# A change to a kernel

A Trainium2 kernel in raw Bass. Each change is traced through the code before it is run; then its result is given, and at the end why.

## The inputs

From the reference program:

~~~python
kernel_name = 'mk_seq_preln_d1_jaxref_r4_f5af25'
~~~

The reference program's inputs, by name, type and shape:

~~~text
L0_attn_x: float32 [4, 1024, 256]
L0_attn_w_qkv: float32 [256, 3072]
L0_attn_w_conv: float32 [16, 1, 13, 1]
L0_attn_w_fc: float32 [1024, 256]
L0_attn_b_fc: float32 [256]
L0_ffn_router_w: float32 [8, 256]
L0_ffn_w_gate: float32 [8, 512, 256]
L0_ffn_w_up: float32 [8, 512, 256]
L0_ffn_w_down: float32 [8, 256, 512]
~~~

## The kernel

This version passes the check below. Parts that the changes do not touch are left out, as marked.

~~~python
import math
from contextlib import ExitStack
import concourse.bass as bass
from concourse import mybir
F32 = mybir.dt.float32
I32 = mybir.dt.int32
U32 = mybir.dt.uint32
ALU = mybir.AluOpType
ACT = mybir.ActivationFunctionType
AX = mybir.AxisListType.X
P = 128
B, N, D = 4, 1024, 256
H, DH, M = 16, 64, 64
INNER = H * DH
J = H // 2
KD = D // P
RT = N // P
ITERS = 6
TAPS = 13
HALO = TAPS // 2
TO = P - 2 * HALO
CT = -(-N // TO)
LAST = N - (CT - 1) * TO
PADN = (CT - 1) * TO + P
NQ = B * J
EPS = 1e-5
E, F = 8, 512
JITTER2 = 0.02
TOK = B * N
REGION = TOK + P
ZROW = E * REGION
NTILE = (2 * TOK + E * (P - 1)) // P + 1
NTILE += -NTILE % 4
ROW = D + 4
QT = B * CT
RSQRT_MAGIC = float(0x5F3759DF)
BIG = 3.0e38
G = 3
STARTED = (
    "a_x_used", "c1_sim", "c1_ut", "c2_sim", "c2_x1_0", "c2_x1_1", "c2_conv", "x1n_out0",
    "x1n_out1", "c2_x1tp", "a_xnt_out", "a_lm", "c1_tp", "c1_v3mm", "c2_y", "c2_lgmm",
    "a_xn_out", "a_tp",
    "c1_exp", "c2_a1", "c2_x1n", "x1_out0", "x1_out1", "a_xnt",
    "c1_e3b", "c1_e3a", "c1_utb", "c1_v3", "i_zt", "c2_sub", "c2_cvt", "c2_lg", "d_free",
)
class Chain:
    def __init__(self, eng, sem):
        self.eng, self.sem, self.base, self.n = eng, sem, 0, 0
    def step(self, ins):
        ins.then_inc(self.sem, 1)
        self.n += 1
    def sync(self):
        self.eng.wait_ge(self.sem, self.base + self.n)
    def link(self, ins):
        self.step(ins)
        self.sync()
    def enter(self, i, per_turn):
        self.start, self.per_turn, self.n0 = self.base + self.n, per_turn, self.n
        self.base, self.n = self.start + i * per_turn, 0
    def leave(self, turns):
        assert self.n == self.per_turn, (self.n, self.per_turn)
        self.base, self.n = self.start + turns * self.per_turn, 0
def layer(nc, x, w_qkv, wq_t, wk_t, conv_band, w_fc, b_fc, router_t, w_gu, w_down, out):
    with ExitStack() as ctx:
        def sb(name, words):
            return ctx.enter_context(nc.sbuf_tensor(name, [P, words], F32))
        def sem(name):
            return ctx.enter_context(nc.semaphore(name))
        def dram(name, shape):
            return nc.dram_tensor(name, shape, F32, kind="Internal").ap()
# ... lines 71 to 75 left out
        def at(start, words):
            return mem[:, start:start + words]
        SQ = NQ * P
# ... lines 79 to 92 left out
        xr = at(o, 2 * D).rearrange("p (u c) -> p u c", u=2)
        x1 = at(o + 2 * D, 2 * D).rearrange("p (u c) -> p u c", u=2)
        x1n = at(o + 4 * D, 2 * D).rearrange("p (u c) -> p u c", u=2)
        bfc = at(o + 6 * D, D)
        o += J * D
# ... lines 98 to 104 left out
        def routing(*dims):
            nonlocal ro
            words = math.prod(dims)
            ro += words
            names = "abc"[:len(dims)]
            return at(ro - words, words).rearrange(f"p ({' '.join(names)}) -> p {' '.join(names)}",
                                                   **dict(zip(names[1:], dims[1:])))
# ... lines 112 to 137 left out
        def take(words):
            nonlocal o
            o += words
            return at(o - words, words)
# ... lines 142 to 162 left out
        zz = small[:, 192:200]
        mv2 = small[:, 200:204].rearrange("p (u c) -> p u c", u=2)
        st2 = small[:, 204:216].rearrange("p (u c) -> p u c", u=2)
        rs2 = small[:, 216:218]
        tm2 = small[:, 218:220]
        nmx = small[:, 220:222]
# ... lines 169 to 180 left out
        ps = ctx.enter_context(nc.psum_tensor("ps", [P, 8 * 512], F32))
        def bank(i, n=1):
            return ps[:, i * 512:(i + n) * 512]
        S = {}
        def s(name):
            if name not in S:
                S[name] = sem(name)
            return S[name]
        def use2(b, t):
            return ((CT + 1 - t % 2) // 2) * b + t // 2 + 1
        def group(b, t):
            return CT // G * b + t // G + 1
        def wait_alone(eng, name, count):
            eng.wait_ge(s(name), count)
            eng.sem_inc(s("passed"), 1)
        def x_loads(b, t):
            return 16 * (2 * group(b, t) + 2 * b + (2 if t // G == CT // G - 1 else 0))
        def c2_batches(eng, step, steps, ch=None, links=0):
            def body(b, first, last):
                def tile(op, k, t):
                    if t >= k:
                        if not last:
                            op(b, t - k)
                    elif not first:
                        op(b - 1, CT + t - k)
                for t in range(steps if last else CT):
                    step(b, t, lambda op, k: tile(op, k, t), first, last)
            body(0, True, False)
            with eng.Fori(1, B) as b:
                if ch:
                    ch.enter(b - 1, links)
                body(b, False, False)
                if ch:
                    ch.leave(B - 1)
            body(B, False, True)
        block = ctx.enter_context(nc.Block())
        x_t = x.rearrange("b (t p) c -> b p t c", p=P)
        @block.sync
        def _(sp):
            for name in STARTED:
# ... lines 221 to 251 left out
            def down_weights(half):
                es = slice(4 * half, 4 * half + 4)
                sp.dma_start(w_d_s[:, es], w_down[es].rearrange("e p f c -> p e f c")).then_inc(s("wd_in"), 16)
            def dispatch_rows(b, t):
                wait_alone(sp, "d_free", 1 + group(b, t) - 1)
                for i in (t + 1, t + 2):
                    wait_alone(sp, f"x1n_out{i % 2}", 1 + 16 * use2(b, i))
                full = G if t + G < CT else G - 1
                for c in range(2):
                    sp.dma_start(xd[0:TO, 0:full, c, 0:D],
                                 x1n_d[b, TO * t:TO * (t + full), :].rearrange("(v p) c -> p v c", v=full))\
                      .then_inc(s("d_x_in"), 16)
                    if full < G:
                        sp.dma_start(xd[0:LAST, full, c, 0:D], x1n_d[b, TO * (t + full):N, :]).then_inc(s("d_x_in"), 16)
            def batch_columns(b, t):
                sp.wait_ge(s("c2_sim"), 1 + CT * b)
                sp.dma_start(xnt, xnt_d[b].rearrange("p (k n) -> p k n", k=KD)).then_inc(s("c2_xnt_in"), 16)
            def residual_rows(b, t):
                rows, u = (TO if t < CT - 1 else LAST), t % 2
                sp.wait_ge(s(f"c2_x1_{u}"), 1 + use2(b, t) - 1)
                sp.dma_start(xr[0:rows, u], x[b, TO * t:TO * t + rows, :]).then_inc(s(f"c2_xr_in{u}"), 16)
            def c2_loads(b, t, tile, first, last):
                if t == 0 and not first:
                    tile(batch_columns, 0)
                if last and t == 0:
                    sp.wait_ge(s("c2_g1mm"), KD * B)
                    down_weights(1)
                tile(residual_rows, 2)
                if t % G == 0:
                    tile(dispatch_rows, CT)
                if last and t == 2:
                    sp.wait_ge(s("c2_y"), 1 + QT)
                    down_weights(0)
            c2_batches(sp, c2_loads, CT)
            sp.wait_ge(s("d_tab"), 1)
            for e in range(E):
# ... lines 288 to 292 left out
            def expert_rows(i, first):
                for v in range(4):
                    if not first:
                        sp.wait_ge(s(f"m_sc{v}"), 16 * i)
                    r = sp.value_load(t_row[0:1, bass.ds(4 * i + v, 1)].bitcast(I32), min_val=0, max_val=ZROW)
                    sp.dma_start(xs[:, v], xs_d[bass.ds(r, P), :]).then_inc(s(f"m_xs_in{v}"), 16)
# ... lines 299 to 304 left out
        def _(pool):
            ch = Chain(pool, s("pool_chain"))
            ch.link(pool.memset(ident[:, :], 0.0))
            ch.link(pool.affine_select(out=ident[:, :], in_=ident[:, :], compare_op=ALU.not_equal, fill=1.0,
                                       base=0, pattern=[[-1, P]], channel_multiplier=1))
            for eye, c in ((eye7, 7.0), (eye15, 15.0), (eye13, 13.0 / 4)):
                ch.link(pool.tensor_scalar(eye, ident[:, :], c, 0.0, ALU.mult, ALU.add))
            ch.link(pool.memset(ones[:, :], 1.0))
            ch.link(pool.memset(validf[:, :], 1.0))
            ch.link(pool.affine_select(out=tri[:, :], in_=ones[:, :], compare_op=ALU.is_gt, fill=0.0,
                                       base=0, pattern=[[1, P]], channel_multiplier=-1))
            ch.link(pool.affine_select(out=validf[:, 0:1], in_=validf[:, 0:1], compare_op=ALU.is_ge, fill=0.0,
                                       base=-HALO, pattern=[[0, 1]], channel_multiplier=1))
            ch.link(pool.affine_select(out=validf[:, 1:2], in_=validf[:, 1:2], compare_op=ALU.is_ge, fill=0.0,
                                       base=LAST + HALO - 1, pattern=[[0, 1]], channel_multiplier=-1))
            ch.link(pool.affine_select(out=validf[:, 2:3], in_=validf[:, 2:3], compare_op=ALU.is_ge, fill=0.0,
                                       base=TO - 1, pattern=[[0, 1]], channel_multiplier=-1))
            ch.link(pool.affine_select(out=validf[:, 3:4], in_=validf[:, 3:4], compare_op=ALU.is_ge, fill=0.0,
                                       base=LAST - 1, pattern=[[0, 1]], channel_multiplier=-1))
            ch.link(pool.memset(shift[:, :], 0.0))
            ch.link(pool.affine_select(out=shift[:, :], in_=shift[:, :], compare_op=ALU.not_equal, fill=1.0,
                                       base=-HALO, pattern=[[-1, TO]], channel_multiplier=1))
            ch.link(pool.iota(ecol.bitcast(I32), pattern=[[1, E]], base=-E, channel_multiplier=0))
            ch.link(pool.iota(ebase.bitcast(I32), pattern=[[REGION, E]], base=0, channel_multiplier=0))
            ch.link(pool.iota(t_tau[:, :].bitcast(I32), pattern=[[1, NTILE]], base=0, channel_multiplier=0))
            ch.link(pool.iota(tokid.bitcast(I32), pattern=[[TO, CT], [0, 2]], base=0, channel_multiplier=1))
            ch.link(pool.memset(pad[:, :], 0.0))
            ch.link(pool.iota(pad[:, D + 1:D + 2].bitcast(I32), pattern=[[0, 1]], base=2 * TOK, channel_multiplier=1))
            ch.link(pool.memset(xnt[:, :, 0:HALO], 0.0))
            ch.link(pool.memset(xnt[:, :, HALO + N:PADN], 0.0))
            ch.link(pool.memset(q_bd[0:64, :, :, 64:128], 0.0))
            ch.link(pool.memset(q_bd[64:128, :, :, 0:64], 0.0))
            ch.link(pool.memset(k_bd[0:64, :, :, 64:128], 0.0))
            ch.link(pool.memset(k_bd[64:128, :, :, 0:64], 0.0))
            ch.link(pool.memset(v3[0:64, :, :, 64:128], 0.0))
            ch.sync()
            pool.memset(v3[64:128, :, :, 0:64], 0.0).then_inc(s("consts"), 1)
            pool.wait_ge(s("a_x_used"), 1 + B)
            ch.link(pool.memset(zt[0:64, :, 64:128], 0.0))
            ch.sync()
            pool.memset(zt[64:128, :, 0:64], 0.0).then_inc(s("zt_zero"), 1)
            pool.wait_ge(s("b_k_act"), J)
            pool.wait_ge(s("b_k_dve"), J)
            pool.tensor_copy(k_st[0:64], k_bd[0:64, :, :, 0:64]).then_inc(s("b_kst"), 1)
            pool.tensor_copy(k_st[64:128], k_bd[64:128, :, :, 64:128]).then_inc(s("b_kst"), 1)
            pool.wait_ge(s("b_sums"), 2)
            pool.partition_all_reduce(zz[:, 2:4], zz[:, 0:2], P, bass.bass_isa.ReduceOp.max).then_inc(s("b_gmax"), 1)
            pool.wait_ge(s("band_in"), 16)
            pool.tensor_tensor(band, band, shift[:, :].unsqueeze(1).to_broadcast([P, H, TO]), ALU.add)\
                .then_inc(s("band_ok"), 1)
            pool.wait_ge(s("bfc_in"), 16)
            def norm_rows(b, t):
                rows, u, q = (TO if t < CT - 1 else LAST), t % 2, CT * b + t
                pool.wait_ge(s("c2_guess"), q + 1)
                v, r, w = zz[:, 4 + u:5 + u], rs2[:, u:u + 1], tm2[:, u:u + 1]
                for n in range(3):
                    ch.link(pool.tensor_tensor(w, r, r, ALU.mult))
                    ch.step(pool.tensor_tensor(w, w, v, ALU.mult))
                    wait_alone(pool, "pool_chain", ch.base + ch.n)
                    ch.link(pool.tensor_scalar(w, w, -0.5, 1.5, ALU.mult, ALU.add))
                    ch.step(pool.tensor_tensor(r, r, w, ALU.mult))
                    ch.sync()
                pool.wait_ge(s(f"x1n_out{u}"), 1 + 16 * (use2(b, t) - 1))
                wait_alone(pool, "c2_x1tp", 1 + (q - 1 if t >= 1 else CT * b))
                pool.tensor_scalar(x1n[0:rows, u], x1[0:rows, u], mv2[0:rows, u, 0:1], rs2[0:rows, u:u + 1],
                                   ALU.subtract, ALU.mult).then_inc(s("c2_x1n"), 1)
            def add_bias(b, t):
                rows, u = (TO if t < CT - 1 else LAST), t % 2
                pool.wait_ge(s(f"c2_xr_in{u}"), 16 * use2(b, t))
                pool.tensor_tensor(xr[0:rows, u], xr[0:rows, u], bfc[0:rows], ALU.add).then_inc(s("c2_xrb"), 1)
            def weigh(b, t):
                u, q = t % 2, CT * b + t
                pool.wait_ge(s("c2_rinv"), q + 1)
                pool.wait_ge(s("c2_conv"), 1 + (q - 1 if t >= 1 else CT * b))
                pool.tensor_tensor(a1[:, u], ex[:, u].rearrange("p (h c) -> p h c", h=H),
                                   ri[:, 16 * u:16 * u + 16].unsqueeze(2).to_broadcast([P, H, M]),
                                   ALU.mult).then_inc(s("c2_a1"), 1)
            def scatter(b, t):
                rows = TO if t < CT - 1 else LAST
                for c in range(2):
                    pool.indirect_dma_start(
                        out=xs_d, out_offset=bass.IndirectOffsetOnAxis(ap=idx[0:rows, t % G, c:c + 1].bitcast(U32), axis=0),
                        in_=xd[0:rows, t % G, c], in_offset=None).then_inc(s("d_sc"), 16)
            def scatter_two(b, t):
                pool.wait_ge(s("d_x_in"), x_loads(b, t))
                wait_alone(pool, "d_meta", group(b, t))
                scatter(b, t - 1)
                scatter(b, t)
            def scatter_last(b, t):
                scatter(b, t)
                pool.wait_ge(s("d_sc"), 32 * G * group(b, t))
                pool.sem_inc(s("d_free"), 1)
            def c2_pool(b, t, tile, first, last):
                tile(weigh, 0)
                tile(add_bias, 2)
                tile(norm_rows, 3)
                if t % G == G - 2:
                    tile(scatter_two, CT)
                if t % G == G - 1:
                    tile(scatter_last, CT)
            c2_batches(pool, c2_pool, CT, ch, 12 * CT)
            for u in range(2):
                pool.wait_ge(s(f"x1_out{u}"), 1 + 16 * use2(B - 1, CT - 2 + (CT - u) % 2))
            def add_rows(i, first):
                for v in range(4):
                    if v > 0:
                        pool.wait_ge(s(f"m_sc{v - 1}"), 16 * (i + 1))
                    elif not first:
                        pool.wait_ge(s("m_sc3"), 16 * i)
                    wait_alone(pool, "m_y", 4 * i + v + 1)
                    pool.indirect_dma_start(
                        out=out_rows, out_offset=bass.IndirectOffsetOnAxis(ap=xs[:, v, D + 1:D + 2].bitcast(U32), axis=0),
                        in_=ys[:, v], in_offset=None, bounds_check=TOK - 1, oob_is_err=False,
                        compute_op=ALU.add).then_inc(s(f"m_sc{v}"), 16)
            out_rows = out.rearrange("b n c -> (b n) c")
            add_rows(0, True)
            with pool.Fori(1, NTILE // 4) as i:
                add_rows(i, False)
        @block.scalar
        def _(act):
            act.wait_ge(s("consts"), 1)
            with act.Fori(0, B) as b:
                act.wait_ge(s("a_xnt_out"), 1 + 16 * b)
                act.wait_ge(s("a_lm"), 1 + KD * b)
                for g in range(4):
                    half, k = g // 2, g % 2
                    act.wait_ge(s("a_tp"), 1 + 4 * b + g + 1)
                    act.activation(xnt[:, k, HALO + 512 * half:HALO + 512 * half + 512], bank(2 * k + half),
                                   ACT.Copy).then_inc(s("a_xnt"), 1)
            for j in range(J):
                act.wait_ge(s("b_lm"), 2 * j + 1)
                act.activation(q_bd[0:64, j, :, 0:64], bank(2 * j % 8)[0:64, 0:B * M].rearrange("p (b m) -> p b m", b=B),
                               ACT.Copy, scale=DH ** -0.5 / (N // M)).then_inc(s("b_q_act"), 1)
                act.wait_ge(s("b_lm"), 2 * j + 2)
                act.activation(k_bd[0:64, j, :, 0:64], bank((2 * j + 1) % 8)[0:64, 0:B * M].rearrange("p (b m) -> p b m", b=B),
                               ACT.Copy, scale=1.0 / (N // M)).then_inc(s("b_k_act"), 1)
            for g in range(B):
                act.wait_ge(s("b_sub"), g + 1)
                act.activation(sm2[:, J * g:J * g + J], sm2[:, J * g:J * g + J], ACT.Exp).then_inc(s("b_exp"), 1)
            for g in range(4):
                act.wait_ge(s("b_at_tp"), 2 * g + 1)
                act.activation(att[:, 8 * g:8 * g + 4], bank(2 * g).rearrange("p (q c) -> p q c", q=4),
                               ACT.Copy).then_inc(s("b_at_act"), 1)
            def c1_tail(b, j):
                q = J * b + j
                act.wait_ge(s("c1_ut"), 1 + q + 1)
                act.wait_ge(s("c1_v3mm"), 1 + q)
                act.activation(utb, bank(6)[:, 0:KD * P].rearrange("p (k c) -> p k c", k=KD), ACT.Copy)\
                   .then_inc(s("c1_utb"), 1)
            with act.Fori(0, B) as b:
                for k in range(KD):
                    act.wait_ge(s("c1_g3mm"), 2 * b + k + 1)
# ... lines 457 to 485 left out
            def store_rows(b, t):
                rows, u, q = (TO if t < CT - 1 else LAST), t % 2, CT * b + t
                act.wait_ge(s(f"c2_x1_{u}"), 1 + use2(b, t))
                act.dma_start(out[b, TO * t:TO * t + rows, :], x1[0:rows, u]).then_inc(s(f"x1_out{u}"), 16)
            def store_norm(b, t):
                rows, u, q = (TO if t < CT - 1 else LAST), t % 2, CT * b + t
                act.wait_ge(s("c2_x1n"), 1 + q + 1)
                act.dma_start(x1n_d[b, TO * t:TO * t + rows, :], x1n[0:rows, u]).then_inc(s(f"x1n_out{u}"), 16)
            def norm_columns(b, t):
                rows, q = (TO if t < CT - 1 else LAST), CT * b + t
                act.wait_ge(s("c2_x1tp"), 1 + q + 1)
                act.wait_ge(s("c2_lgmm"), 1 + q)
                act.activation(x1t[:, :, 0:rows], bank(7)[:, 0:KD * rows].rearrange("p (k c) -> p k c", k=KD),
                               ACT.Copy).then_inc(s("c2_x1t"), 1)
            def g1_out(b, t):
                for k in range(KD):
                    act.wait_ge(s("c2_g1mm"), 2 * b + k + 1)
                    act.activation(g1[:, k], bank(2 * k, 2), ACT.Copy, scale=DH ** -0.5).then_inc(s("c2_g1"), 1)
            def exponentials(b, t):
                act.wait_ge(s("c2_sub"), 1 + CT * b + t + 1)
                act.activation(ex[:, t % 2], ex[:, t % 2], ACT.Exp).then_inc(s("c2_exp"), 1)
            def conv_out(b, t):
                u, q = t % 2, CT * b + t
                act.wait_ge(s("c2_conv"), 1 + q + 1)
                act.wait_ge(s("c2_y"), 1 + (q - 1 if t >= 1 else CT * b))
                act.activation(cvt[:, u], bank(4, 2).rearrange("p (j c) -> p j c", j=J)[:, :, 0:TO],
                               ACT.Copy).then_inc(s("c2_cvt"), 1)
            def gap_exponentials(b, t):
                act.wait_ge(s("d_hot"), group(b, t))
                act.activation(gap_exp, gap, ACT.Exp, scale=-1.0).then_inc(s("d_exp"), 1)
            def c2_act(b, t, tile, first, last):
# ... lines 517 to 527 left out
                if t % G == 0:
                    tile(gap_exponentials, CT)
            c2_batches(act, c2_act, CT)
            def xs_columns(n, v, free):
                act.wait_ge(s("m_xtp"), n + 1)
                if not free:
                    act.wait_ge(s("m_up"), n - 1)
                act.activation(xst[:, v % 2], bank(6)[:, 0:D].rearrange("p (k c) -> p k c", k=KD), ACT.Copy)\
                   .then_inc(s("m_xst"), 1)
            def hidden_columns(n, v, free):
                act.wait_ge(s("m_htp"), n + 1)
                if not free:
                    act.wait_ge(s("m_down"), n - 1)
                act.activation(hidt[:, v % 2], bank(4).rearrange("p (f c) -> p f c", f=4), ACT.Copy)\
                   .then_inc(s("m_ht"), 1)
            def expert_tiles(i, first, last):
                for v in range(4):
                    n = 4 * i + v
                    act.wait_ge(s("m_gate"), n + 1)
                    if not (first and v < 2):
                        act.wait_ge(s("m_hid"), n - 1)
                    act.activation(sil[:, v % 2], bank(v % 2), ACT.Silu).then_inc(s("m_sil"), 1)
                    if not (first and v == 0):
                        hidden_columns(n - 1, v + 3, first and v < 3)
                    if not (last and v == 3):
                        xs_columns(n + 1, v + 1, first and v == 0)
            xs_columns(0, 0, True)
# ... lines 555 to 560 left out
        def _(dve):
            ch = Chain(dve, s("dve_chain"))
            dve.wait_ge(s("consts"), 1)
            with dve.Fori(0, B) as b:
                ch.enter(b, 2 * RT + 11)
                dve.wait_ge(s("a_x_in"), 16 * (b + 1))
                for t in range(RT):
                    ch.step(dve.bn_stats(stats[:, t], xb[:, t]))
                wait_alone(dve, "dve_chain", ch.base + ch.n)
                for t in range(RT):
                    ch.step(dve.bn_aggr(mv[:, t], stats[:, t]))
                ch.sync()
                ch.link(dve.tensor_scalar(ve, mv[:, :, 1], EPS, None, ALU.add))
                ch.link(dve.tensor_scalar(rs.bitcast(I32), ve.bitcast(I32), -0.5, RSQRT_MAGIC, ALU.mult, ALU.add))
# ... lines 575 to 580 left out
                for t in range(RT):
                    dve.tensor_scalar(xnb[:, t], xb[:, t], mv[:, t, 0:1], rs[:, t:t + 1], ALU.subtract, ALU.mult)\
                       .then_inc(s("a_xn"), 1)
                dve.wait_ge(s("a_xn"), RT * b + RT)
# ... lines 585 to 599 left out
            for g in range(B):
# ... lines 601 to 603 left out
                ch.link(dve.tensor_reduce(mx2[:, sl], pg, AX, ALU.max))
                dve.tensor_tensor(sm2[:, sl], pg, mx2[:, sl].unsqueeze(2).to_broadcast([P, J, M]), ALU.subtract)\
                   .then_inc(s("b_sub"), 1)
            dve.wait_ge(s("zt_zero"), 1)
# ... lines 608 to 619 left out
            for g in range(4):
                dve.wait_ge(s("b_at_tp"), 2 * g + 2)
                ch.step(dve.tensor_copy(att[:, 8 * g + 4:8 * g + 8], bank(2 * g + 1).rearrange("p (q c) -> p q c", q=4)))
            ch.sync()
            dve.wait_ge(s("b_at_act"), 4)
            ch.link(dve.tensor_reduce(sm2s, att, AX, ALU.add))
# ... lines 626 to 631 left out
            def c1_tail(b, j):
                q, u = J * b + j, j % 2
                dve.wait_ge(s("c1_v3mm"), 1 + q + 1)
                for hf in range(2):
                    r = slice(64 * hf, 64 * hf + 64)
                    dve.tensor_scalar(v3[r, b, j, 64 * hf:64 * hf + 64], bank(7)[r, 64 * hf:64 * hf + 64],
                                      r3[r, u:u + 1], None, ALU.mult).then_inc(s("c1_v3"), 1)
            with dve.Fori(0, B) as b:
                ch.enter(b, 2 * J)
                for j in range(J):
                    u, q = j % 2, J * b + j
                    dve.wait_ge(s("c1_sim"), 1 + q + 1)
                    ch.link(dve.tensor_reduce(mx[:, u:u + 1], bank(2 * u, 2), AX, ALU.max))
                    dve.wait_ge(s("c1_exp"), 1 + (q - 1 if j >= 1 else J * b))
                    dve.tensor_scalar(nmx[:, u:u + 1], mx[:, u:u + 1], -1.0, None, ALU.mult).then_inc(s("c1_nmx"), 1)
                    dve.wait_ge(s("c1_tp"), 1 + q + 1)
                    dve.wait_ge(s("c1_ut"), 1 + q)
                    dve.tensor_copy(e3t[:, 4:8], bank(5).rearrange("p (t c) -> p t c", t=4)).then_inc(s("c1_e3b"), 1)
                    if j >= 1:
                        c1_tail(b, j - 1)
                    dve.wait_ge(s("c1_exp"), 1 + q + 1)
                    ch.link(dve.reciprocal(r3[:, u:u + 1], s3[:, u:u + 1]))
                c1_tail(b, J - 1)
                ch.leave(B)
            def bracket(name_in, count, g, c, eye, dst, name_out):
                dve.wait_ge(s(name_in), count)
                dve.scalar_tensor_tensor(out=dst[:, 8 * g:8 * g + 8], in0=bank(2 * g, 2).rearrange("p (q c) -> p q c", q=8),
                                         scalar=c, in1=eye.unsqueeze(1).to_broadcast([P, 8, P]),
                                         op0=ALU.mult, op1=ALU.add).then_inc(s(name_out), 1)
            with dve.Fori(0, ITERS) as it:
                for g in range(4):
                    bracket("i_azmm", 4 * it + g + 1, g, -1.0, eye7, tt, "i_t1")
                for g in range(4):
                    bracket("i_t1tp", 4 * it + g + 1, g, -1.0, eye7, azt, "i_azt")
                for g in range(4):
                    bracket("i_t1mm", 4 * it + g + 1, g, -1.0, eye15, tt, "i_t2")
                for g in range(4):
                    bracket("i_t2mm", 4 * it + g + 1, g, -0.25, eye13, tt, "i_t3")
            def rows_out(b, t):
                rows, u, q = (TO if t < CT - 1 else LAST), t % 2, CT * b + t
                dve.wait_ge(s("c2_y"), 1 + q + 1)
                dve.wait_ge(s("c2_xrb"), q + 1)
                dve.wait_ge(s(f"x1_out{u}"), 1 + 16 * (use2(b, t) - 1))
                dve.wait_ge(s("c2_x1n"), 1 + (q - 1 if t >= 1 else CT * b))
                dve.tensor_tensor(x1[0:rows, u], bank(6)[0:rows, 0:D], xr[0:rows, u], ALU.add)\
                   .then_inc(s(f"c2_x1_{u}"), 1)
                dve.wait_ge(s(f"c2_x1_{u}"), 1 + use2(b, t))
                ch.step(dve.bn_stats(st2[0:rows, u], x1[0:rows, u]))
                wait_alone(dve, "dve_chain", ch.base + ch.n)
                ch.link(dve.bn_aggr(mv2[0:rows, u], st2[0:rows, u]))
                ch.link(dve.tensor_scalar(zz[:, 4 + u:5 + u], mv2[:, u, 1:2], EPS, None, ALU.add))
                dve.tensor_scalar(rs2[:, u:u + 1].bitcast(I32), zz[:, 4 + u:5 + u].bitcast(I32), -0.5, RSQRT_MAGIC,
                                  ALU.mult, ALU.add).then_inc(s("c2_guess"), 1)
            def logits_out(b, t):
                rows, q = (TO if t < CT - 1 else LAST), CT * b + t
                dve.wait_ge(s("c2_lgmm"), 1 + q + 1)
                dve.tensor_copy(logits[0:rows, t], bank(7)[0:rows, 256:256 + E]).then_inc(s("c2_lg"), 1)
            for g in range(NQ // 4):
                dve.wait_ge(s("p_mm"), g + 1)
                dve.tensor_copy(pm[:, g // 2, 4 * (g % 2):4 * (g % 2) + 4],
                                bank(2 + 2 * (g % 2), 2).rearrange("p (s c) -> p s c", s=4)).then_inc(s("p_pm"), 1)
            ch.step(dve.memset(mv2, 1.0))
            ch.step(dve.memset(logits, 0.0))
            for v in (ecol, ebase, t_tau[:, :]):
                ch.step(dve.tensor_copy(v, v.bitcast(I32)))
            ch.sync()
            ch.link(dve.tensor_copy(run[:, :], ebase))
            ec = lambda a: a.unsqueeze(1).to_broadcast([P, G, E])
            bc = lambda a: a.unsqueeze(2).to_broadcast([P, G, E])
            def choices(b, t):
                dve.wait_ge(s("c2_lg"), 1 + CT * b + t + G)
                lg = logits[:, t:t + G]
                ch.link(dve.scalar_tensor_tensor(out=ab, in0=lg, scalar=-1.0, in1=lg, op0=ALU.mult, op1=ALU.max))
                for c in range(2):
                    if c == 1:
                        ch.link(dve.scalar_tensor_tensor(out=t2, in0=one_hot[:, 0], scalar=-BIG, in1=lg,
                                                         op0=ALU.mult, op1=ALU.add))
                        lg = t2
                    ch.link(dve.tensor_reduce(top[:, c], lg, AX, ALU.max))
                    ch.link(dve.tensor_tensor(gap[:, c], bc(top[:, c]), lg, ALU.subtract))
                    ch.link(dve.scalar_tensor_tensor(out=t1, in0=gap[:, c], scalar=0.0, in1=ec(ecol),
                                                     op0=ALU.is_equal, op1=ALU.mult))
                    ch.link(dve.tensor_reduce(first_e, t1, AX, ALU.min))
                    ch.link(dve.tensor_tensor(one_hot[:, c], bc(first_e), ec(ecol), ALU.is_equal))
                ch.link(dve.tensor_tensor(t1, one_hot[:, 0], one_hot[:, 1], ALU.add))
                full = G if t + G < CT else G - 1
                if full < G:
                    ch.link(dve.tensor_scalar(hot[:, full], t1[:, full], validf[:, 3:4], None, ALU.mult))
                dve.tensor_scalar(hot[:, 0:full], t1[:, 0:full], validf[:, 2:3], None, ALU.mult).then_inc(s("d_hot"), 1)
            def take_counts(b, t):
                dve.wait_ge(s("d_cnt"), group(b, t))
                dve.tensor_copy(cnt, bank(7)[:, 272:272 + 2 * G * E].rearrange("p (r v e) -> p r v e", r=2, v=G))\
                   .then_inc(s("d_taken"), 1)
            def slots(b, t):
                t -= 1
                dve.wait_ge(s("d_exp"), group(b, t))
                for c in range(2):
                    ch.link(dve.tensor_tensor(t1, ab, bc(top[:, c]), ALU.max))
                    ch.link(dve.scalar_tensor_tensor(out=t1, in0=t1, scalar=JITTER2, in1=gap[:, c],
                                                     op0=ALU.mult, op1=ALU.is_ge))
                    ch.link(dve.tensor_tensor(t1, t1, gap_exp[:, c], ALU.mult))
                    ch.link(dve.tensor_reduce(weight[:, :, c], t1, AX, ALU.add))
                ch.link(dve.reciprocal(weight, weight))
                dve.wait_ge(s("d_taken"), group(b, t))
                for v in range(G):
                    ch.step(dve.tensor_tensor(pos[:, v], cnt[:, 0, v], run[:, :], ALU.add))
                    ch.link(dve.tensor_tensor(run[:, :], cnt[:, 1, v], run[:, :], ALU.add))
                for c in range(2):
                    ch.link(dve.tensor_tensor(t1, one_hot[:, c], pos, ALU.mult))
                    ch.link(dve.tensor_reduce(slot[:, :, c], t1, AX, ALU.add))
                dve.wait_ge(s("d_free"), 1 + group(b, t) - 1)
                ch.step(dve.tensor_copy(xd[:, :, :, D], weight))
                ch.step(dve.tensor_copy(xd[:, :, :, D + 1].bitcast(I32), tokid[:, t:t + G].bitcast(I32)))
                ch.step(dve.tensor_copy(idx.bitcast(I32), slot))
                ch.sync()
                dve.tensor_scalar(tokid[:, t:t + G].bitcast(I32), tokid[:, t:t + G].bitcast(I32), float(N), None,
                                  ALU.add).then_inc(s("d_meta"), 1)
            def less_max(b, t):
                u, q = t % 2, CT * b + t
                m, sc = mx[:, 16 * u:16 * u + 16], bank(2 * u, 2).rearrange("p (h c) -> p h c", h=H)
                dve.wait_ge(s("c2_sim"), 1 + q + 1)
                ch.link(dve.tensor_reduce(m, sc, AX, ALU.max))
                dve.wait_ge(s("c2_a1"), 1 + (q - 1 if t >= 1 else CT * b))
                dve.tensor_tensor(ex[:, u].rearrange("p (h c) -> p h c", h=H), sc,
                                  m.unsqueeze(2).to_broadcast([P, H, M]), ALU.subtract).then_inc(s("c2_sub"), 1)
            def inverse_sums(b, t):
                u, q = t % 2, CT * b + t
                sums, inv = sm[:, 16 * u:16 * u + 16], ri[:, 16 * u:16 * u + 16]
                dve.wait_ge(s("c2_exp"), q + 1)
                ch.link(dve.tensor_reduce(sums, ex[:, u].rearrange("p (h c) -> p h c", h=H), AX, ALU.add))
                if t in (0, CT - 1):
                    ch.link(dve.reciprocal(inv, sums))
                    dve.tensor_scalar(inv, inv, validf[:, t // (CT - 1):t // (CT - 1) + 1], None, ALU.mult)\
                       .then_inc(s("c2_rinv"), 1)
                else:
                    dve.reciprocal(inv, sums).then_inc(s("c2_rinv"), 1)
            def c2_dve(b, t, tile, first, last):
                tile(rows_out, 3)
                if t > 0:
                    tile(less_max, 0)
                else:
                    tile(logits_out, 5)
                    tile(choices, CT)
                    tile(less_max, 0)
                tile(inverse_sums, 0)
                if t % G == 1:
                    tile(take_counts, CT)
                if t > 0:
                    tile(logits_out, 5)
                if t % G == 0 and t > 0:
                    tile(choices, CT)
                if t % G == 1:
                    tile(slots, CT)
            c2_batches(dve, c2_dve, CT, ch, CT * 5 + 2 + CT // G * (13 + 22) + 1)
            dve.wait_ge(s("c2_conv"), 1 + QT)
            dve.wait_ge(s("c2_sim"), 1 + QT)
            dve.wait_ge(s("d_meta"), group(B - 1, CT - 1))
            ch.link(dve.tensor_tensor(n_e, run[:, :], ebase, ALU.subtract))
            ch.link(dve.tensor_copy(n_pad[:, :].bitcast(I32), n_e))
            ch.link(dve.tensor_scalar(te.bitcast(I32), n_e, float(P - 1), None, ALU.add))
            ch.link(dve.tensor_scalar(te.bitcast(I32), te.bitcast(I32), 7, None, ALU.logical_shift_right))
            ch.link(dve.tensor_copy(nt, te.bitcast(I32)))
            ch.link(dve.tensor_copy(te, nt))
            src, dst, sh = te, tb, 1
            while sh < E:
                ch.step(dve.tensor_copy(dst[:, 0:sh], src[:, 0:sh]))
                ch.link(dve.tensor_tensor(dst[:, sh:], src[:, sh:], src[:, 0:E - sh], ALU.add))
                src, dst, sh = dst, src, 2 * sh
            ends = src
            ch.link(dve.tensor_tensor(tc, ends, nt, ALU.subtract))
            ch.link(dve.scalar_tensor_tensor(out=tc, in0=tc, scalar=-float(P), in1=ebase, op0=ALU.mult, op1=ALU.add))
            big = ex[:, 0, 0:NTILE * E].rearrange("p (t e) -> p t e", t=NTILE)
            tbc = lambda a: a.unsqueeze(2).to_broadcast([P, NTILE, E])
            tec = lambda a: a.unsqueeze(1).to_broadcast([P, NTILE, E])
            ch.link(dve.tensor_tensor(big, tbc(t_tau[:, :]), tec(ends), ALU.is_ge))
            ch.link(dve.tensor_reduce(t_eid[:, :], big, AX, ALU.add))
            ch.link(dve.tensor_scalar(t_a[:, :], t_eid[:, :], -float(E), None, ALU.add))
            ch.link(dve.tensor_tensor(big, tbc(t_a[:, :]), tec(ecol), ALU.is_equal))
            ch.link(dve.tensor_tensor(big, big, tec(tc), ALU.mult))
            ch.link(dve.tensor_reduce(t_row[:, :], big, AX, ALU.add))
            ch.link(dve.scalar_tensor_tensor(out=t_row[:, :], in0=t_tau[:, :], scalar=float(P), in1=t_row[:, :],
                                             op0=ALU.mult, op1=ALU.add))
            ch.link(dve.tensor_scalar(t_a[:, :], t_a[:, :], 0.0, None, ALU.is_equal))
            ch.link(dve.tensor_scalar(t_tau[:, :], t_row[:, :], -1.0, float(ZROW), ALU.mult, ALU.add))
            ch.link(dve.tensor_tensor(t_tau[:, :], t_tau[:, :], t_a[:, :], ALU.mult))
            ch.link(dve.tensor_tensor(t_row[:, :].bitcast(I32), t_row[:, :], t_tau[:, :], ALU.add))
            ch.link(dve.tensor_scalar(t_eid[:, :].bitcast(I32), t_eid[:, :], float(E - 1), None, ALU.min))
            dve.memset(t_a[:, 0:1], 0.0).then_inc(s("d_tab"), 1)
            def expert_out(i, n, v, free):
                dve.wait_ge(s("m_down"), n + 1)
                if not free:
                    dve.wait_ge(s(f"m_sc{v}"), 16 * i)
                dve.tensor_scalar(ys[:, v], bank(5)[:, 0:D], xs[:, v, D:D + 1], None, ALU.mult).then_inc(s("m_y"), 1)
            def expert_tiles(i, first, second):
                for v in range(4):
                    n = 4 * i + v
                    dve.wait_ge(s("m_sil"), n + 1)
                    dve.wait_ge(s("m_up"), n + 1)
                    if not (first and v < 2):
                        dve.wait_ge(s("m_htp"), n - 1)
                    dve.tensor_tensor(hid[:, v % 2], sil[:, v % 2], bank(2 + v % 2), ALU.mult).then_inc(s("m_hid"), 1)
                    if v > 0:
                        expert_out(i, n - 1, v - 1, first)
                    elif not first:
                        expert_out(i - 1, n - 1, 3, second)
            expert_tiles(0, True, False)
# ... lines 838 to 842 left out
        def _(pe):
# ... lines 844 to 883 left out
            def c1_sim(b, j):
                q, u = J * b + j, j % 2
                pe.wait_ge(s("c1_exp"), 1 + (q - 1 if j >= 1 else J * b))
                for half in range(2):
                    for k in range(KD):
                        mm = pe.matmul(bank(2 * u + half), g3[:, k, j * P:(j + 1) * P],
                                       xnt[:, k, HALO + 512 * half:HALO + 512 * half + 512],
                                       start=(k == 0), stop=(k == KD - 1))
                mm.then_inc(s("c1_sim"), 1)
            def c1_v3(b, j):
                q = J * b + j
                pe.wait_ge(s("c1_utb"), 1 + q + 1)
                pe.wait_ge(s("c1_v3"), 1 + 2 * q)
                for k in range(KD):
                    mm = pe.matmul(bank(7)[:, 0:P], utb[:, k], wv[:, k, j * P:(j + 1) * P],
                                   start=(k == 0), stop=(k == KD - 1))
                mm.then_inc(s("c1_v3mm"), 1)
# ... lines 901 to 935 left out
            def products(lhs, rhs, waits, name):
                for g in range(4):
                    for w, n in waits:
                        pe.wait_ge(s(w), n + g)
                    for q in range(8 * g, 8 * g + 8):
                        o_ = ps[:, q * P:(q + 1) * P]
                        mm = pe.transpose(o_, lhs[:, q], idt) if rhs is None else \
                            pe.matmul(o_, lhs[:, q], rhs[:, q], start=True, stop=True)
                    mm.then_inc(s(name), 1)
# ... lines 945 to 952 left out
            def landmark_values(g):
                pe.wait_ge(s("i_zt"), 1 + 4 * (ITERS - 1) + g // 2 + 1)
                if g >= 2:
                    pe.wait_ge(s("p_wt"), g - 1)
                for i in range(4):
                    q = 4 * g + i
                    mm = pe.matmul(bank(g % 2)[:, i * P:(i + 1) * P], v3[:, q // J, q % J], zt[:, q], start=True, stop=True)
                mm.then_inc(s("p_wt_mm"), 1)
# ... lines 961 to 975 left out
            def c2_sim(b, t):
                q, u = CT * b + t, t % 2
                pe.wait_ge(s("c2_sub"), 1 + (q - 1 if t >= 1 else CT * b))
                for half in range(2):
                    for k in range(KD):
                        mm = pe.matmul(bank(2 * u + half), xnt[:, k, TO * t:TO * t + P], g1[:, k, 512 * half:512 * half + 512],
                                       start=(k == 0), stop=(k == KD - 1))
                mm.then_inc(s("c2_sim"), 1)
            def c2_tp(b, t):
                rows, u, q = (TO if t < CT - 1 else LAST), t % 2, CT * b + t
                pe.wait_ge(s("c2_x1n"), 1 + q + 1)
                pe.wait_ge(s("c2_lg"), 1 + q)
                for k in range(KD):
                    mm = pe.transpose(bank(7)[:, k * rows:(k + 1) * rows], x1n[0:rows, u, k * P:(k + 1) * P],
                                      ident[0:rows, 0:rows])
                mm.then_inc(s("c2_x1tp"), 1)
            def c2_lg(b, t):
                rows, q = (TO if t < CT - 1 else LAST), CT * b + t
                pe.wait_ge(s("c2_x1t"), q + 1)
                for k in range(KD):
                    mm = pe.matmul(bank(7)[0:rows, 256:256 + E], x1t[:, k, 0:rows], rw[:, k * E:(k + 1) * E],
                                   start=(k == 0), stop=(k == KD - 1))
                mm.then_inc(s("c2_lgmm"), 1)
            def c2_g1(b, t):
                pe.wait_ge(s("c2_sub"), 1 + CT * b)
                for k in range(KD):
                    for j in range(J):
                        mm = pe.matmul(bank(2 * k, 2)[:, j * P:(j + 1) * P], wqt[:, j, k * P:(k + 1) * P],
                                       k_bd[:, j, b], start=True, stop=True)
                    mm.then_inc(s("c2_g1mm"), 1)
            def c2_first_sim(b, t):
                pe.wait_ge(s("c2_g1"), KD * b + KD)
                pe.wait_ge(s("c2_xnt_in"), 16 * (b + 1))
                c2_sim(b, 0)
            def c2_conv(b, t):
                u, q = t % 2, CT * b + t
                if t == 0:
                    pe.wait_ge(s("band_ok"), 1)
                pe.wait_ge(s("c2_a1"), 1 + q + 1)
                pe.wait_ge(s("c2_cvt"), 1 + q)
                for h in range(H):
                    c = 64 * (h % 2)
                    mm = pe.matmul(bank(4, 2)[c:c + 64, (h // 2) * P:(h // 2) * P + TO], a1[:, u, h], band[:, h],
                                   start=True, stop=True)
                mm.then_inc(s("c2_conv"), 1)
            def c2_y(b, t):
                rows, u, q = (TO if t < CT - 1 else LAST), t % 2, CT * b + t
                pe.wait_ge(s("c2_cvt"), 1 + q + 1)
                if t >= 1:
                    pe.wait_ge(s(f"c2_x1_{1 - u}"), 1 + use2(b, t - 1))
                else:
                    pe.wait_ge(s("c2_x1_0"), 1 + use2(b, 0) - 1)
                for j in range(J):
                    mm = pe.matmul(bank(6)[0:rows, 0:D], cvt[:, u, j, 0:rows], pm[:, b, j],
                                   start=(j == 0), stop=(j == J - 1))
                mm.then_inc(s("c2_y"), 1)
            def c2_counts(b, t):
                pe.wait_ge(s("d_hot"), group(b, t))
                for r, rows_of in enumerate((tri, ones)):
                    mm = pe.matmul(bank(7)[:, 272 + r * G * E:272 + (r + 1) * G * E], rows_of[:, :],
                                   hot.rearrange("p v e -> p (v e)"), start=True, stop=True)
                mm.then_inc(s("d_cnt"), 1)
            def counts_taken(b, t):
                pe.wait_ge(s("d_taken"), group(b, t))
            def c2_pe(b, t, tile, first, last):
# ... lines 1041 to 1062 left out
                tile(c2_tp, 4)
            c2_batches(pe, c2_pe, CT)
            pe.wait_ge(s("wgu_in"), 16 * KD)
            pe.wait_ge(s("wd_in"), 32)
            pe.wait_ge(s("d_tab"), 1)
            def expert(n):
                return pe.value_load(t_eid[0:1, bass.ds(n, 1)].bitcast(I32), min_val=0, max_val=E - 1)
            def x_columns(i, n, v, free):
                pe.wait_ge(s(f"m_xs_in{v}"), 16 * (i + 1))
                if not free:
                    pe.wait_ge(s("m_xst"), n)
                for k in range(KD):
                    mm = pe.transpose(bank(6)[:, k * P:(k + 1) * P], xs[:, v, k * P:(k + 1) * P], idt)
                mm.then_inc(s("m_xtp"), 1)
            def hidden(c, e, u):
                for k in range(KD):
                    mm = pe.matmul(bank(2 * c + u), xst[:, u, k], w_gu_s[:, e, k, c], start=(k == 0), stop=(k == KD - 1))
                mm.then_inc(s(("m_gate", "m_up")[c]), 1)
            def h_columns(n, u, free):
                pe.wait_ge(s("m_hid"), n + 1)
                if not free:
                    pe.wait_ge(s("m_ht"), n)
                for f in range(4):
                    mm = pe.transpose(bank(4)[:, f * P:(f + 1) * P], hid[:, u, f * P:(f + 1) * P], idt)
                mm.then_inc(s("m_htp"), 1)
            def down(e, n, u, free):
                pe.wait_ge(s("m_ht"), n + 1)
                if not free:
                    pe.wait_ge(s("m_y"), n)
                for f in range(4):
                    mm = pe.matmul(bank(5)[:, 0:D], hidt[:, u, f], w_d_s[:, e, f], start=(f == 0), stop=(f == 3))
                mm.then_inc(s("m_down"), 1)
            def expert_tiles(i, first, last):
                for v in range(4):
                    n, u = 4 * i + v, v % 2
                    e = expert(n)
                    pe.wait_ge(s("m_xst"), n + 1)
                    if not (first and v < 2):
                        pe.wait_ge(s("m_hid"), n - 1)
                    hidden(0, e, u)
                    if v < 3:
                        x_columns(i, n + 1, v + 1, False)
                    elif not last:
                        x_columns(i + 1, n + 1, 0, False)
                    if not (first and v == 0):
                        h_columns(n - 1, 1 - u, first and v == 1)
                    hidden(1, e, u)
                    if not (first and v == 0):
                        down(expert(n - 1), n - 1, 1 - u, first and v == 1)
            x_columns(0, 0, 0, True)
# ... lines 1113 to 1118 left out
_OUT = (B, N, D)
def kernel(**inputs):
# ... lines 1121 to 1145 left out
    for name in list(arrays):
        arrays[name] = np.ascontiguousarray(arrays[name])
        args.append(nc.dram_tensor(name, arrays[name].shape, mybir.dt.from_np(arrays[name].dtype), kind="ExternalInput").ap())
    args.append(nc.dram_tensor("out", _OUT, F32, kind="ExternalOutput").ap())
# ... lines 1150 to 1153 left out
~~~

## The check

Each version is built for the chip and then run in the instruction-level simulator with its race detector on. The run must end, and the outputs must be finite and agree with the reference within bounds. A version can fail by a data race, a semaphore race, a deadlock, NaN or inf, wrong values, a read of memory that it has not written, or a refusal by the build. The simulator fills memory that was never written with NaN and refuses most reads of bytes that still belong to an earlier tile. The race detector takes semaphore waits and drains, with what follows from them, as order. Queue order serves between TensorE's matmuls and transposes, except in the row-tile case below; on another engine it does not order a compute instruction's write after an earlier compute instruction's read, whatever the distance. It also counts as data races, when nothing orders them, two engines on one PSUM bank and 32-partition quadrant, reads included; two matmuls from different row tiles of one tiling mode into one bank and quadrant; and two Pool instructions in which different Q7 cores both read or both write the same 16 partitions, the cores being counted from each operand's start partition. A wait on an engine's compute instruction covers its earlier compute instructions. Most reads of SBUF or PSUM bytes last written under another tensor's name are refused, padding included.

## Change 1, to the kernel above

~~~diff
--- before.py
+++ after.py
@@ -353,8 +353,8 @@
             pool.tensor_tensor(band, band, shift[:, :].unsqueeze(1).to_broadcast([P, H, TO]), ALU.add)\
                 .then_inc(s("band_ok"), 1)
             pool.wait_ge(s("bfc_in"), 16)
-            def norm_rows(b, t):
-                rows, u, q = (TO if t < CT - 1 else LAST), t % 2, CT * b + t
+            def inverse_deviation(b, t):
+                u, q = t % 2, CT * b + t
                 pool.wait_ge(s("c2_guess"), q + 1)
                 v, r, w = zz[:, 4 + u:5 + u], rs2[:, u:u + 1], tm2[:, u:u + 1]
                 for n in range(3):
@@ -362,12 +362,10 @@
                     ch.step(pool.tensor_tensor(w, w, v, ALU.mult))
                     wait_alone(pool, "pool_chain", ch.base + ch.n)
                     ch.link(pool.tensor_scalar(w, w, -0.5, 1.5, ALU.mult, ALU.add))
-                    ch.step(pool.tensor_tensor(r, r, w, ALU.mult))
-                    ch.sync()
-                pool.wait_ge(s(f"x1n_out{u}"), 1 + 16 * (use2(b, t) - 1))
-                wait_alone(pool, "c2_x1tp", 1 + (q - 1 if t >= 1 else CT * b))
-                pool.tensor_scalar(x1n[0:rows, u], x1[0:rows, u], mv2[0:rows, u, 0:1], rs2[0:rows, u:u + 1],
-                                   ALU.subtract, ALU.mult).then_inc(s("c2_x1n"), 1)
+                    if n < 2:
+                        ch.link(pool.tensor_tensor(r, r, w, ALU.mult))
+                    else:
+                        pool.tensor_tensor(r, r, w, ALU.mult).then_inc(s("c2_rs"), 1)
             def add_bias(b, t):
                 rows, u = (TO if t < CT - 1 else LAST), t % 2
                 pool.wait_ge(s(f"c2_xr_in{u}"), 16 * use2(b, t))
@@ -397,12 +395,12 @@
             def c2_pool(b, t, tile, first, last):
                 tile(weigh, 0)
                 tile(add_bias, 2)
-                tile(norm_rows, 3)
+                tile(inverse_deviation, 3)
                 if t % G == G - 2:
                     tile(scatter_two, CT)
                 if t % G == G - 1:
                     tile(scatter_last, CT)
-            c2_batches(pool, c2_pool, CT, ch, 12 * CT)
+            c2_batches(pool, c2_pool, CT, ch, 11 * CT)
             for u in range(2):
                 pool.wait_ge(s(f"x1_out{u}"), 1 + 16 * use2(B - 1, CT - 2 + (CT - u) % 2))
             def add_rows(i, first):
@@ -682,6 +680,13 @@
                 ch.link(dve.tensor_scalar(zz[:, 4 + u:5 + u], mv2[:, u, 1:2], EPS, None, ALU.add))
                 dve.tensor_scalar(rs2[:, u:u + 1].bitcast(I32), zz[:, 4 + u:5 + u].bitcast(I32), -0.5, RSQRT_MAGIC,
                                   ALU.mult, ALU.add).then_inc(s("c2_guess"), 1)
+            def norm_rows(b, t):
+                rows, u, q = (TO if t < CT - 1 else LAST), t % 2, CT * b + t
+                dve.wait_ge(s("c2_rs"), q + 1)
+                dve.wait_ge(s(f"x1n_out{u}"), 1 + 16 * (use2(b, t) - 1))
+                dve.wait_ge(s("c2_x1tp"), 1 + (q - 1 if t >= 1 else CT * b))
+                dve.tensor_scalar(x1n[0:rows, u], x1[0:rows, u], mv2[0:rows, u, 0:1], rs2[0:rows, u:u + 1],
+                                  ALU.subtract, ALU.mult).then_inc(s("c2_x1n"), 1)
             def logits_out(b, t):
                 rows, q = (TO if t < CT - 1 else LAST), CT * b + t
                 dve.wait_ge(s("c2_lgmm"), 1 + q + 1)
@@ -771,9 +776,12 @@
                     tile(less_max, 0)
                 else:
                     tile(logits_out, 5)
+                    tile(norm_rows, 4)
                     tile(choices, CT)
                     tile(less_max, 0)
                 tile(inverse_sums, 0)
+                if t > 0:
+                    tile(norm_rows, 4)
                 if t % G == 1:
                     tile(take_counts, CT)
                 if t > 0:
~~~

### Trace

1. The diff, hunk by hunk.
 - Pool `norm_rows` becomes `inverse_deviation`. It keeps the three Newton rounds on `zz`, `rs2`, `tm2`.
 - The final multiply for n = 2 increments the new semaphore `c2_rs` in place of `pool_chain`. The `x1n_out`, `c2_x1tp` waits and the `x1n` write leave Pool.
 - `c2_pool` calls `inverse_deviation` at lag 3. The per-turn chain count goes from 12 * CT to 11 * CT.
 - The Vector queue gets a `norm_rows(b, t)` with waits on `c2_rs`, `x1n_out{u}`, `c2_x1tp`. It writes `x1n` and increments `c2_x1n`.
 - `c2_dve` calls it at lag 4: at t = 0 after `logits_out`, otherwise after `inverse_sums`.

2. Constants: TO = 128 - 12 = 116, CT = 9, LAST = 1024 - 8 * 116 = 96, G = 3, B = 4. In `c2_batches`, `tile(op, k)` at step t runs `op(b, t - k)` if t >= k, unless the body is the last. For t < k it runs `op(b - 1, 9 + t - k)`, unless the body is the first.

3. Does the Pool chain count still balance? Rounds n = 0 and 1 give two links, one step and one more link: 4 each. Round n = 2 gives link, step, link: 3. The sum is 11. In a loop turn, steps 0 to 2 serve tiles 6 to 8 of b - 1 and steps 3 to 8 serve tiles 0 to 5 of b, so 9 tiles and 99 increments, equal to 11 * CT. The assertion in `leave` holds. The Vector `norm_rows` takes no chain step, so `CT * 5 + 2 + ...` stays right.

4. Is `c2_rs` counted right? It is not in `STARTED` and begins at 0. Pool adds one per tile in order, and the wait is `q + 1`, which means tile q is done. One engine increments it. The earlier `r` writes are linked, and the last one is covered by its own increment, so `rs2` is complete when the Vector queue reads it.

5. Are the new operands legal? `x1n`, `x1`, `mv2` and `rs2` are SBUF slices starting at partition 0, and the Vector engine already runs this subtract-multiply form for `xnb`. The scalars are both [rows, 1] fp32.

6. Is the `x1n` write ordered after its readers? Tile q reuses slot u = t % 2. `x1n_out{u}` at `1 + 16 * (use2 - 1)` covers the preceding store from that slot. `c2_x1tp` at `1 + (q - 1)` covers transposes through q - 2, and at t = 0 `1 + 9b` covers through q - 1. The t = 0 form is needed because tile 8 and the next tile 0 both have u = 0. Both waits moved with the write.

7. May `rows_out` overwrite `x1`, `mv2` or `rs2` before the delayed `norm_rows` reads them? `rows_out(b, t)` writes slot u after `dve.wait_ge(s("c2_x1n"), 1 + (q - 1 if t >= 1 else CT * b))`. For t >= 1 that needs tiles through q - 2; for t = 0 it needs every tile through q - 1. The wait gives data safety. But `c2_x1n` is now incremented by the queue that waits on it, so program order needs checking.

8. First body, b = 0. Step 3: `rows_out(0, 0)` waits `c2_x1n >= 1`, satisfied by the starting increment (`c2_x1n` is in `STARTED`). Step 4: `rows_out(0, 1)` waits for 1 + 0 = 1, then `norm_rows(0, 0)` makes it 2. Step 5: `rows_out(0, 2)` waits for 1 + 1 = 2, already there. Step 8: `rows_out(0, 5)` waits for 5; norms 0 to 3 have run by step 7, giving 5; then `norm_rows(0, 4)` gives 6. Inside a batch, the lag of 4 fits.

9. First loop turn, b = 1.
 - Step 0: `rows_out(0, 6)` waits for 6, met. `norm_rows(0, 5)` gives 7.
 - Step 1: `rows_out(0, 7)` waits for 7, met. `norm_rows(0, 6)` gives 8.
 - Step 2: `rows_out(0, 8)` waits for 8, met. `norm_rows(0, 7)` gives 9.
 - Step 3: `tile(rows_out, 3)` comes first in `c2_dve` and is `rows_out(1, 0)`. Its q is 9 and t = 0, so it waits `c2_x1n >= 1 + 9 * 1 = 10`. The value is 9.

10. Who can supply the tenth count? It belongs to `norm_rows(0, 8)`, which is `tile(norm_rows, 4)` at step 3, since 9 + 3 - 4 = 8. In `c2_dve` that call comes after `rows_out`, `less_max(1, 3)` and `inverse_sums(1, 3)`, all on the same queue. The wait in front holds the queue, so the increment behind it is never issued. No printed line elsewhere increments `c2_x1n`; the only former producer on Pool was removed.

11. Could the start value be larger than 1? The loop body over `STARTED` is left out. The readers `c2_tp` and `store_norm` wait `1 + q + 1` for tile q, which agrees with an initial 1 and one per tile; a higher start would let them pass before the tile is written. So the count of 9 at step 3 stands.

12. Was this order sound before? Pool ran the norm at lag 3, so tile (0, 8) was normalised at Pool step 2 and depended on `rows_out(0, 8)` from Vector step 2. The tenth count then came from another engine, with nothing behind `rows_out(1, 0)` needed. The move to lag 4 on the same queue creates the cycle.

13. Does another fault come before that? Pool's `tm2` and `zz` reuse at tile q + 2 is behind `c2_guess`, which is behind `c2_x1n` of tile q and so `c2_rs`. `norm_rows(0, 0)` at Vector step 4 needs Pool's step 3 work, which needs `c2_guess` from Vector step 3, already issued. The `c2_x1tp` waits of batch 0 ask for transposes at least two tiles back. `c2_act` and `c2_pe` are partly left out, but the cycle in step 10 lies within the Vector queue.

14. Weighing: data order holds in the steps traced, and the chain counts balance. The self-wait at batch 1, step 3 is met on every schedule, with `c2_x1n` at 9 against 10. The forecast is that the Vector queue stops there, and Pool, TensorE and the stores stop behind it: a deadlock.

Verdict before the run: it deadlocks (chance of passing: 3 in 100).

### Result

The version deadlocked.

~~~text
DeadlockException: Deadlock detected!
simulate(): machine quiescent with 39 timeline(s) still parked — deadlock:
  core 0 I-1188: parked on SemWait { wait: SyncWait { sync_type: semaphore, id: 169, ant_name: Some("c2_rinv"), wait_mode: sem_ge_reg, wait_value: None, wait_reg: Some("Pool_tmp_1185") }, receive_overhead_ns: 8 }
  core 0 I-2288: parked on SemWait { wait: SyncWait { sync_type: semaphore, id: 129, ant_name: Some("c2_sub"), wait_mode: sem_ge_reg, wait_value: None, wait_reg: Some("Activation_tmp_2285") }, receive_overhead_ns: 8 }
  core 0 I-3686: parked on SemWait { wait: SyncWait { sync_type: semaphore, id: 120, ant_name: Some("c2_x1n"), wait_mode: sem_ge_reg, wait_value: None, wait_reg: Some("DVE_tmp_3477") }, receive_overhead_ns: 7 }
  core 0 I-6328: parked on SemWait { wait: SyncWait { sync_type: semaphore, id: 104, ant_name: Some("c2_x1_0"), wait_mode: sem_ge_reg, wait_value: None, wait_reg: Some("PE_tmp_6325") }, receive_overhead_ns: 29 }
[cut]
~~~

## Trying a fix

Steps 9 and 10 found it: I-3686, parked on `c2_x1n` with `DVE_tmp_3477`, is the wait in `rows_out(1, 0)` for 10 against 9. I-1188 (`c2_rinv`), I-2288 (`c2_sub`) and I-6328 (`c2_x1_0`) wait for later Vector work. The list is cut.

~~~diff
--- before.py
+++ after.py
@@ -772,4 +772,6 @@
                     dve.reciprocal(inv, sums).then_inc(s("c2_rinv"), 1)
             def c2_dve(b, t, tile, first, last):
+                if t == 3:
+                    tile(norm_rows, 4)
                 tile(rows_out, 3)
                 if t > 0:
@@ -781,5 +783,5 @@
                     tile(less_max, 0)
                 tile(inverse_sums, 0)
-                if t > 0:
+                if t not in (0, 3):
                     tile(norm_rows, 4)
                 if t % G == 1:
~~~

At step 3 `norm_rows(b - 1, 8)` now precedes `rows_out(b, 0)`, so the tenth count comes first; the wait still guards slot 0. Its `c2_rs` comes from Pool step 2, and its `c2_x1tp` and `x1n_out0` counts concern tile 6, as the old Pool norm required. Each tile is normalised once, and chain totals stay. Left-out queue orders and a race hidden in later batches are the remaining risks, and they look small. Chance of passing: 88 in 100.

The patched version passed the check.

The run confirms that moving the step 3 norm ahead of `rows_out` ends the deadlock, and the check found no second fault; the patched version was not run on a chip. The patch cures the fault, keeps the norm on the Vector queue and leaves the wait whole. At step 3 the wait for Pool's `c2_rs` of tile 8 now stands in front of `rows_out`, `less_max` and `inverse_sums`.

## Why change 1 failed

A wait at the head of an in-order queue cannot be met by an increment behind it; this follows from the program order of the Vector code. Before the change Pool issued the norm at lag 3, so the count came from another queue. The Trainium skill's page "Debugging Trainium Hangs" names unsatisfiable semaphore waits as a usual cause of hangs, so a chip would hang too; this was not run.

The trace in hindsight. The forecast of a deadlock was right, and steps 9 and 10 decided it. A recount of step 3 gives 11 Pool increments per tile and 99 per turn, as it says. Step 11 rested on the left-out body of the `STARTED` loop and inferred the start value 1 from the readers' waits; the stop on `c2_x1n` agrees with it. Step 13 left the hidden parts of `c2_act` and `c2_pe` open. The patched version changes only the place of the step 3 call, and its pass shows no other fault for the check.

To carry over. When a pipelined stage moves to the queue that also waits on its semaphore, run the waits by hand across the batch boundary, where `1 + CT * b` asks for one tile more than `1 + (q - 1)`, and check that each count that now comes from this queue is issued ahead of its wait.
